# DLRM tower: double-buffered ScalarE one-hots, layer-2 accumulators moved into the gram PSUM banks, and a new interleaving of the four tiles

A Trainium2 kernel in raw Bass, reviewed for correctness before it was run.

## The reference

~~~python
import numpy as np
import jax
import jax.numpy as jnp
def _softmax(x, axis=-1):
    return jax.nn.softmax(x, axis=axis)
def _gelu(x):
    return jax.nn.gelu(x, approximate=True)
def _silu(x):
    return jax.nn.silu(x)
def _sigmoid(x):
    return jax.nn.sigmoid(x)
def _layernorm(x, axis=-1, eps=1e-05):
    m = jnp.mean(x, axis=axis, keepdims=True)
    v = jnp.var(x, axis=axis, keepdims=True)
    return (x - m) / jnp.sqrt(v + eps)
def _scatter_add(tgt, idx, src, axis=0):
    return tgt.at[idx].add(src)
def _segment_sum(src, seg, n):
    return jax.ops.segment_sum(src, seg, n)
kernel_name = 'mk_dlrm_tower_d1_rec_r8_39d510'
def setup_inputs(seed: int=0):
    np.random.seed(seed)
    _w = jnp.asarray
    def _rec_inputs():
        import jax
        import jax.numpy as jnp
        _tk = jax.random.key(seed)
        ids = jnp.stack([jax.random.randint(jax.random.fold_in(_tk, 200 + f), (512,), 0, v, jnp.int32) for f, v in enumerate([1250, 1000, 1000, 125000, 1250, 12500, 1250, 12500, 1250, 1250, 1250, 1250, 1000, 1000, 1000, 12500, 1250, 1250, 1000, 1000, 1250, 12500, 12500, 12500, 1000, 1000])], axis=1)
        tbl_0 = 0.05 * jax.random.normal(jax.random.fold_in(_tk, 500 + 0), (1250, 128), jnp.float32)
        tbl_1 = 0.05 * jax.random.normal(jax.random.fold_in(_tk, 500 + 1), (1000, 128), jnp.float32)
        tbl_2 = 0.05 * jax.random.normal(jax.random.fold_in(_tk, 500 + 2), (1000, 128), jnp.float32)
        tbl_3 = 0.05 * jax.random.normal(jax.random.fold_in(_tk, 500 + 3), (125000, 128), jnp.float32)
        tbl_4 = 0.05 * jax.random.normal(jax.random.fold_in(_tk, 500 + 4), (1250, 128), jnp.float32)
        tbl_5 = 0.05 * jax.random.normal(jax.random.fold_in(_tk, 500 + 5), (12500, 128), jnp.float32)
        tbl_6 = 0.05 * jax.random.normal(jax.random.fold_in(_tk, 500 + 6), (1250, 128), jnp.float32)
        tbl_7 = 0.05 * jax.random.normal(jax.random.fold_in(_tk, 500 + 7), (12500, 128), jnp.float32)
        tbl_8 = 0.05 * jax.random.normal(jax.random.fold_in(_tk, 500 + 8), (1250, 128), jnp.float32)
        tbl_9 = 0.05 * jax.random.normal(jax.random.fold_in(_tk, 500 + 9), (1250, 128), jnp.float32)
        tbl_10 = 0.05 * jax.random.normal(jax.random.fold_in(_tk, 500 + 10), (1250, 128), jnp.float32)
        tbl_11 = 0.05 * jax.random.normal(jax.random.fold_in(_tk, 500 + 11), (1250, 128), jnp.float32)
        tbl_12 = 0.05 * jax.random.normal(jax.random.fold_in(_tk, 500 + 12), (1000, 128), jnp.float32)
        tbl_13 = 0.05 * jax.random.normal(jax.random.fold_in(_tk, 500 + 13), (1000, 128), jnp.float32)
        tbl_14 = 0.05 * jax.random.normal(jax.random.fold_in(_tk, 500 + 14), (1000, 128), jnp.float32)
        tbl_15 = 0.05 * jax.random.normal(jax.random.fold_in(_tk, 500 + 15), (12500, 128), jnp.float32)
        tbl_16 = 0.05 * jax.random.normal(jax.random.fold_in(_tk, 500 + 16), (1250, 128), jnp.float32)
        tbl_17 = 0.05 * jax.random.normal(jax.random.fold_in(_tk, 500 + 17), (1250, 128), jnp.float32)
        tbl_18 = 0.05 * jax.random.normal(jax.random.fold_in(_tk, 500 + 18), (1000, 128), jnp.float32)
        tbl_19 = 0.05 * jax.random.normal(jax.random.fold_in(_tk, 500 + 19), (1000, 128), jnp.float32)
        tbl_20 = 0.05 * jax.random.normal(jax.random.fold_in(_tk, 500 + 20), (1250, 128), jnp.float32)
        tbl_21 = 0.05 * jax.random.normal(jax.random.fold_in(_tk, 500 + 21), (12500, 128), jnp.float32)
        tbl_22 = 0.05 * jax.random.normal(jax.random.fold_in(_tk, 500 + 22), (12500, 128), jnp.float32)
        tbl_23 = 0.05 * jax.random.normal(jax.random.fold_in(_tk, 500 + 23), (12500, 128), jnp.float32)
        tbl_24 = 0.05 * jax.random.normal(jax.random.fold_in(_tk, 500 + 24), (1000, 128), jnp.float32)
        tbl_25 = 0.05 * jax.random.normal(jax.random.fold_in(_tk, 500 + 25), (1000, 128), jnp.float32)
        _rk = jax.random.fold_in(_tk, 7)
        r_dense_features = -0.000520686 + 1.00062 * jax.random.normal(jax.random.fold_in(_rk, 101), (512, 128), jnp.float32)
        W_top1 = 0.0405887 * jax.random.normal(jax.random.fold_in(_tk, 801), (607, 512), jnp.float32)
        W_top2 = 0.0441942 * jax.random.normal(jax.random.fold_in(_tk, 802), (512, 256), jnp.float32)
        W_top3 = 0.0625 * jax.random.normal(jax.random.fold_in(_tk, 803), (256, 1), jnp.float32)
        b_top1 = jnp.zeros((512,), jnp.float32)
        b_top2 = jnp.zeros((256,), jnp.float32)
        return (r_dense_features, ids, tbl_0, tbl_1, tbl_2, tbl_3, tbl_4, tbl_5, tbl_6, tbl_7, tbl_8, tbl_9, tbl_10, tbl_11, tbl_12, tbl_13, tbl_14, tbl_15, tbl_16, tbl_17, tbl_18, tbl_19, tbl_20, tbl_21, tbl_22, tbl_23, tbl_24, tbl_25, W_top1, b_top1, W_top2, b_top2, W_top3)
    r_dense_features, ids, tbl_0, tbl_1, tbl_2, tbl_3, tbl_4, tbl_5, tbl_6, tbl_7, tbl_8, tbl_9, tbl_10, tbl_11, tbl_12, tbl_13, tbl_14, tbl_15, tbl_16, tbl_17, tbl_18, tbl_19, tbl_20, tbl_21, tbl_22, tbl_23, tbl_24, tbl_25, W_top1, b_top1, W_top2, b_top2, W_top3 = _rec_inputs()
    def _L0_rec_setup():
        import jax, jax.numpy as jnp
        import numpy as np
        NUM_SPARSE = 26
        EMBED_DIM = 128
        BATCH = 2048
        key = jax.random.key(seed)
        k1, k2 = jax.random.split(key)
        dense_features = jax.random.normal(k1, (BATCH, EMBED_DIM), dtype=jnp.float32)
        sparse_features = jax.random.normal(k2, (BATCH, NUM_SPARSE, EMBED_DIM), dtype=jnp.float32)
        return {'dense_features': dense_features, 'sparse_features': sparse_features}
    _L0_rec_all = _L0_rec_setup()
    _L0_rec_in = {k: v for k, v in _L0_rec_all.items() if k in ()}
    del _L0_rec_all
    return {'r_dense_features': r_dense_features, 'ids': ids, 'tbl_0': tbl_0, 'tbl_1': tbl_1, 'tbl_2': tbl_2, 'tbl_3': tbl_3, 'tbl_4': tbl_4, 'tbl_5': tbl_5, 'tbl_6': tbl_6, 'tbl_7': tbl_7, 'tbl_8': tbl_8, 'tbl_9': tbl_9, 'tbl_10': tbl_10, 'tbl_11': tbl_11, 'tbl_12': tbl_12, 'tbl_13': tbl_13, 'tbl_14': tbl_14, 'tbl_15': tbl_15, 'tbl_16': tbl_16, 'tbl_17': tbl_17, 'tbl_18': tbl_18, 'tbl_19': tbl_19, 'tbl_20': tbl_20, 'tbl_21': tbl_21, 'tbl_22': tbl_22, 'tbl_23': tbl_23, 'tbl_24': tbl_24, 'tbl_25': tbl_25, 'W_top1': W_top1, 'b_top1': b_top1, 'W_top2': W_top2, 'b_top2': b_top2, 'W_top3': W_top3}
def reference(r_dense_features, ids, tbl_0, tbl_1, tbl_2, tbl_3, tbl_4, tbl_5, tbl_6, tbl_7, tbl_8, tbl_9, tbl_10, tbl_11, tbl_12, tbl_13, tbl_14, tbl_15, tbl_16, tbl_17, tbl_18, tbl_19, tbl_20, tbl_21, tbl_22, tbl_23, tbl_24, tbl_25, W_top1, b_top1, W_top2, b_top2, W_top3):
    import jax
    import jax.numpy as jnp
    def _L0_rec_ref(dense_features, sparse_features):
        import jax, jax.numpy as jnp
        import numpy as np
        NUM_SPARSE = 26
        EMBED_DIM = 128
        BATCH = 2048
        F = NUM_SPARSE + 1
        combined = jnp.concatenate([dense_features[:, None, :], sparse_features], axis=1)
        interactions = jnp.einsum('bfd,bgd->bfg', combined, combined)
        iu, ju = jnp.triu_indices(F, k=1)
        interactions_flat = interactions[:, iu, ju]
        return jnp.concatenate([dense_features, interactions_flat], axis=1)
    e = jnp.stack([tbl_0[ids[:, 0]], tbl_1[ids[:, 1]], tbl_2[ids[:, 2]], tbl_3[ids[:, 3]], tbl_4[ids[:, 4]], tbl_5[ids[:, 5]], tbl_6[ids[:, 6]], tbl_7[ids[:, 7]], tbl_8[ids[:, 8]], tbl_9[ids[:, 9]], tbl_10[ids[:, 10]], tbl_11[ids[:, 11]], tbl_12[ids[:, 12]], tbl_13[ids[:, 13]], tbl_14[ids[:, 14]], tbl_15[ids[:, 15]], tbl_16[ids[:, 16]], tbl_17[ids[:, 17]], tbl_18[ids[:, 18]], tbl_19[ids[:, 19]], tbl_20[ids[:, 20]], tbl_21[ids[:, 21]], tbl_22[ids[:, 22]], tbl_23[ids[:, 23]], tbl_24[ids[:, 24]], tbl_25[ids[:, 25]]], axis=1)
    z = _L0_rec_ref(r_dense_features, e)
    z = z.reshape(z.shape[0], -1)
    h = jnp.concatenate([z, r_dense_features], axis=1)
    h = jnp.maximum(h @ W_top1 + b_top1, 0.0)
    h = jnp.maximum(h @ W_top2 + b_top2, 0.0)
    y = h @ W_top3
    return y
_drawn_inputs = setup_inputs
def setup_inputs(seed=0):
    import zlib
    import numpy as np
    out = dict(_drawn_inputs(seed))
    spreads = {'b_top1': (0.0, 0.1), 'b_top2': (0.0, 0.1)}
    factors = {}
    for name, (base, spread) in spreads.items():
        noise = np.random.default_rng([zlib.crc32(name.encode()), seed]).standard_normal(out[name].shape)
        drawn = base * np.exp(spread * noise) if base else spread * noise
        out[name] = jnp.asarray(drawn.astype(out[name].dtype))
    for name, factor in factors.items():
        out[name] = (out[name] * factor).astype(out[name].dtype)
    return out
~~~

## The kernel before

This version passed the check below.

~~~python
from contextlib import ExitStack
import concourse.bass as bass
from concourse import mybir
F32 = mybir.dt.float32
F32R = mybir.dt.float32r
I32 = mybir.dt.int32
U32 = mybir.dt.uint32
ALU = mybir.AluOpType
ACT = mybir.ActivationFunctionType
def bass_dlrm_tower(nc, ids, dense, tables, small_ids, small_tables, w1_pairs, w1_dense, w2, params, out):
    P = 128
    B, D = dense.shape
    NT = len(tables)
    NL = len(small_tables)
    NP = NL // 2
    F = NT + NL + 1
    TILES = B // P
    LAST = TILES - 1
    SLOT = 32
    NS = P // SLOT
    NQ = P // NS
    HALF = (F - 1) // 2
    KP = w1_pairs.shape[0]
    NKP = w1_pairs.shape[1]
    H1 = w1_pairs.shape[2]
    H2 = w2.shape[2]
    J1, J2 = H1 // P, H2 // P
    GF = 4
    groups = [list(range(a, min(a + GF, NT))) for a in range(0, NT, GF)]
    NG = len(groups)
    QC = 8
    NCH = NQ // QC
    QB = NQ // 2
    KR = 125
    LK = [small_tables[2 * p].shape[0] // KR for p in range(NP)]
    LKMAX = max(LK)
    kinds = sorted(set(LK))
    OH = 3
    ROWS = 3
    WARM, WARM_ON = 4, 6
    NJ = 1 + NL
    ACT_AT = [6, 3] + [1] * (NP - 2)
    assert all(small_tables[i].shape[0] == LK[i // 2] * KR for i in range(NL))
    def onehots_before(p):
        return sum(k - 1 for k in LK[:p])
    def parts_through(p):
        return 4 + 2 * p
    with ExitStack() as ctx:
        def sb(name, shape, dt=F32):
            return ctx.enter_context(nc.sbuf_tensor(name, shape, dt))
        def psum(name, shape):
            return ctx.enter_context(nc.psum_tensor(name, shape, F32))
        def sem(name):
            return ctx.enter_context(nc.semaphore(name))
        ids_sb = sb("ids_sb", [P, TILES, NT], I32)
        x_sb = sb("x_sb", [P, TILES, D])
        rows = sb("rows", [P, ROWS, NT, D])
        small_ids_sb = sb("small_ids_sb", [NL, B], I32)
        small_ids_r = sb("small_ids_r", [NL, B], F32R)
        select = sb("select", [NL, NL], F32R)
        ids_all = sb("ids_all", [P, 2, 2, B])
        featL = sb("featL", [P, TILES, NJ, P])
        table_sb = sb("table_sb", [P, 2, 2, LKMAX, D])
        table_hi = sb("table_hi", [P, 2, 2, LKMAX, D], F32R)
        table_lo = sb("table_lo", [P, 2, 2, LKMAX, D], F32R)
        onehot = sb("onehot", [P, OH, 2, B], F32R)
        onehot_act = sb("onehot_act", [P, 2, B], F32R)
        distance = sb("distance", [P, 2, B])
        row_no_i = sb("row_no_i", [P, len(kinds), LKMAX], I32)
        row_no = sb("row_no", [P, len(kinds), LKMAX])
        neg_row_no = sb("neg_row_no", [P, len(kinds), LKMAX])
        one = sb("one", [P, 1])
        ident = sb("ident", [P, P])
        featT = sb("featT", [P, 2, NQ, NS, SLOT])
        gramT = sb("gramT", [P, F + HALF, SLOT])
        pairs = sb("pairs", [P, 2, F, HALF])
        pairsT = sb("pairsT", [P, 2, NKP, P])
        w1p_sb = sb("w1p_sb", [P, NKP, H1])
        w1d_sb = sb("w1d_sb", [P, 2, H1])
        w2_sb = sb("w2_sb", [P, J1, H2])
        par_sb = sb("par_sb", [P, J1 + J2 + J2])
        h1T = sb("h1T", [P, 2, J1, P])
        h2T = sb("h2T", [P, 2, J2, P])
        y_sb = sb("y_sb", [1, P, TILES])
        w1x = w1d_sb[:, 0, :]
        tr_ps = psum("tr_ps", [P, 2, GF, P])
        gram_ps = psum("gram_ps", [P, 2, 2, 512])
        mlp_ps = psum("mlp_ps", [P, 2, 512])
        ids_in, small_ids_in, x_in = sem("ids_in"), sem("small_ids_in"), sem("x_in")
        w1p_in, w1d_in, w2_in, par_in = sem("w1p_in"), sem("w1d_in"), sem("w2_in"), sem("par_in")
        rows_in = [[sem(f"rows_in_{t}_{g}") for g in range(NG)] for t in range(TILES)]
        first_in = [sem(f"first_in_{n}") for n in range(4)]
        table_in = [None, None] + [sem(f"table_in_{i}") for i in range(2, NL)]
        ident_zero, ident_ready, pad_zero = sem("ident_zero"), sem("ident_ready"), sem("pad_zero")
        iota_done, row_no_ready, one_ready = sem("iota_done"), sem("row_no_ready"), sem("one_ready")
        select_ready, small_ids_cast = sem("select_ready"), sem("small_ids_cast")
        ids_spread, ids_ready, ids_ready_dve = sem("ids_spread"), sem("ids_ready"), sem("ids_ready_dve")
        hi_ready, lo_ready = sem("hi_ready"), sem("lo_ready")
        onehot_made, onehot_used = sem("onehot_made"), sem("onehot_used")
        distance_made, act_onehot_made = sem("distance_made"), sem("act_onehot_made")
        act_onehot_used = sem("act_onehot_used")
        lookup_stored, joined = sem("lookup_stored"), sem("joined")
        x_turned, x_stored, w1x_ready = sem("x_turned"), sem("x_stored"), sem("w1x_ready")
        tr_done, tr_stored = sem("tr_done"), sem("tr_stored")
        gram_done, gramT_ready = sem("gram_done"), sem("gramT_ready")
        pairs_ready, pairsT_done, pairsT_ready = sem("pairs_ready"), sem("pairsT_done"), sem("pairsT_ready")
        h1_done, h1_ready = sem("h1_done"), sem("h1_ready")
        h2_done, h2_ready = sem("h2_done"), sem("h2_ready")
        y_done, y_ready, y_out = sem("y_done"), sem("y_ready"), sem("y_out")
        def h1_block(t, j):
            if t == LAST:
                return (tr_ps[:, 0, 0, :], tr_ps[:, 1, 0, :], gram_ps[:, 0, 0, 0:P], gram_ps[:, 0, 1, 0:P])[j]
            return mlp_ps[:, j % 2, (j // 2) * P:(j // 2 + 1) * P]
        def pairs_block(t, c):
            if t == LAST:
                return (mlp_ps[0:KP, 1, 0:P], gram_ps[0:KP, 1, 0, 0:P], gram_ps[0:KP, 1, 1, 0:P])[c]
            return gram_ps[0:KP, t % 2, 0, c * P:(c + 1) * P]
        def y_block(t):
            return gram_ps[0:1, t % 2, 1, 0:P]
        def turn(t, g):
            return t * NG + g
        block = ctx.enter_context(nc.Block())
        PARTS = (slice(0, KR // 16 * 16), slice(KR // 16 * 16, KR))
        @block.sync
        def _(sp):
            def first_half(h, m):
                k = LK[0] // 2
                src = small_tables[m].rearrange("(p k) d -> p k d", p=KR)
                for part in PARTS:
                    sp.dma_start(table_sb[part, 0, m, h * k:(h + 1) * k, :],
                                 src[part, h * k:(h + 1) * k, :]).then_inc(first_in[2 * h + m], 16)
            def table(i):
                p = i // 2
                if p >= 2:
                    sp.wait_ge(lo_ready, parts_through(p - 2))
                src = small_tables[i].rearrange("(p k) d -> p k d", p=KR)
                for part in PARTS:
                    sp.dma_start(table_sb[part, p % 2, i % 2, 0:LK[p], :], src[part]).then_inc(table_in[i], 16)
            sp.dma_start(ids_sb[:, :, :], ids.rearrange("(p t) f -> p t f", t=TILES)).then_inc(ids_in, 16)
            sp.dma_start(small_ids_sb[:, :], small_ids).then_inc(small_ids_in, 16)
            for h in range(2):
                for m in range(2):
                    first_half(h, m)
            table(2)
            table(3)
            sp.dma_start(x_sb[:, :, :], dense.rearrange("(p t) d -> p t d", t=TILES)).then_inc(x_in, 16)
            for i in range(4, NL):
                table(i)
            sp.dma_start(par_sb[:, :], params).then_inc(par_in, 16)
            sp.dma_start(w1d_sb[:, :, :], w1_dense).then_inc(w1d_in, 16)
            sp.dma_start(w1p_sb[0:KP, :, :], w1_pairs).then_inc(w1p_in, 16)
            sp.dma_start(w2_sb[:, :, :], w2).then_inc(w2_in, 16)
            sp.wait_ge(y_ready, TILES)
            sp.dma_start(out.rearrange("(a p t) o -> a p (t o)", a=1, t=TILES), y_sb[:, :, :]).then_inc(y_out, 16)
            sp.wait_ge(y_out, 16)
        @block.gpsimd
        def _(pool):
            nc.gpsimd.memset(ident[:, :], 0.0).then_inc(ident_zero, 1)
            pool.wait_ge(ident_zero, 1)
            nc.gpsimd.affine_select(out=ident[:, :], in_=ident[:, :], compare_op=ALU.not_equal, fill=1.0,
                                    base=0, pattern=[[-1, P]], channel_multiplier=1).then_inc(ident_ready, 1)
            for m, n in enumerate(kinds):
                last = nc.gpsimd.iota(row_no_i[:, m, :], pattern=[[1, LKMAX]], base=0, channel_multiplier=n)
            last.then_inc(iota_done, 1)
            pool.wait_ge(ids_in, 16)
            for t in range(TILES):
                for g, fs in enumerate(groups):
                    if t >= ROWS:
                        pool.wait_ge(tr_done, turn(t - ROWS, g) + 1)
                    for f in fs:
                        pool.indirect_dma_start(
                            out=rows[:, t % ROWS, f, :], out_offset=None, in_=tables[f][:, :],
                            in_offset=bass.IndirectOffsetOnAxis(ap=ids_sb[:, t, f:f + 1].bitcast(U32), axis=0),
                        ).then_inc(rows_in[t][g], 16)
        @block.scalar
        def _(act):
            def first_high(h, m):
                k = LK[0] // 2
                act.wait_ge(first_in[2 * h + m], 32)
                nc.scalar.copy(table_hi[0:KR, 0, m, h * k:(h + 1) * k, :],
                               table_sb[0:KR, 0, m, h * k:(h + 1) * k, :]).then_inc(hi_ready, 1)
            def high_part(p, m):
                act.wait_ge(table_in[2 * p + m], 32)
                if p >= 2:
                    act.wait_ge(onehot_used, onehots_before(p - 1))
                nc.scalar.copy(table_hi[0:KR, p % 2, m, 0:LK[p], :],
                               table_sb[0:KR, p % 2, m, 0:LK[p], :]).then_inc(hi_ready, 1)
            def spread_ids(p):
                act.wait_ge(ids_spread, p + 1)
                if p >= 2:
                    act.wait_ge(onehot_used, onehots_before(p - 1))
                nc.scalar.copy(ids_all[0:KR, p % 2, :, :], mlp_ps[0:KR, :, :]).then_inc(ids_ready, 1)
            def last_onehot(p):
                k, kind = LK[p] - 1, kinds.index(LK[p])
                act.wait_ge(ids_ready, p + 1)
                if p >= 1:
                    act.wait_ge(act_onehot_used, p)
                nc.scalar.activation(distance[0:KR, :, :], ids_all[0:KR, p % 2, :, :], ACT.Abs,
                                     bias=neg_row_no[0:KR, kind, k:k + 1]).then_inc(distance_made, 1)
                act.wait_ge(distance_made, p + 1)
                nc.scalar.activation(onehot_act[0:KR, :, :], distance[0:KR, :, :], ACT.Relu, scale=-1.0,
                                     bias=one[0:KR, :]).then_inc(act_onehot_made, 1)
            def store_lookups(p):
                act.wait_ge(onehot_used, onehots_before(p + 1))
                for m in range(2):
                    nc.scalar.copy(featL[:, :, 1 + 2 * p + m, :],
                                   gram_ps[:, p % 2, m, :].rearrange("d (t p) -> d t p", t=TILES)).then_inc(lookup_stored, 1)
            def features(t, g):
                n = turn(t, g)
                fs = groups[g]
                act.wait_ge(tr_done, n + 1)
                if t >= 2 and g == 0:
                    act.wait_ge(gram_done, NCH * (t - 1))
                dst = featT[:, t % 2, :, :, NJ + fs[0]:NJ + fs[-1] + 1].rearrange("d q s f -> d f s q")
                src = tr_ps[:, n % 2, 0:len(fs), :].rearrange("d f (s q) -> d f s q", s=NS)
                nc.scalar.copy(dst, src).then_inc(tr_stored, 1)
            def hidden1(t, js):
                if t >= 2 and js[0] == 0:
                    act.wait_ge(h2_done, J2 * (t - 1))
                for j in js:
                    act.wait_ge(h1_done, t * J1 + j + 1)
                    nc.scalar.activation(h1T[:, t % 2, j, :], h1_block(t, j), ACT.Relu,
                                         bias=par_sb[:, j:j + 1]).then_inc(h1_ready, 1)
            def hidden2(t):
                if t >= 2:
                    act.wait_ge(y_done, t - 1)
                for j in range(J2):
                    act.wait_ge(h2_done, t * J2 + j + 1)
                    nc.scalar.activation(h2T[:, t % 2, j, :], mlp_ps[:, j, 0:P], ACT.Relu,
                                         bias=par_sb[:, J1 + j:J1 + j + 1]).then_inc(h2_ready, 1)
            def result(t):
                act.wait_ge(y_done, t + 1)
                nc.scalar.copy(y_sb[0:1, :, t], y_block(t)).then_inc(y_ready, 1)
            act.wait_ge(ids_spread, 1)
            nc.scalar.copy(ids_all[0:KR, 0, 0, :], mlp_ps[0:KR, 0, :]).then_inc(ids_ready, 1)
            for h in range(2):
                for m in range(2):
                    first_high(h, m)
            act.wait_ge(ids_ready_dve, 1)
            act.wait_ge(row_no_ready, 2)
            act.wait_ge(one_ready, 1)
            last_onehot(0)
            for p in range(NP):
                if p + 1 < NP:
                    high_part(p + 1, 0)
                    high_part(p + 1, 1)
                    spread_ids(p + 1)
                    last_onehot(p + 1)
                if p == 1:
                    act.wait_ge(x_turned, 1)
                    nc.scalar.copy(featL[:, :, 0, :], tr_ps[:, 0, :, :]).then_inc(x_stored, 1)
                if p >= 1:
                    store_lookups(p - 1)
                if p == NP - 1:
                    for g in range(NG):
                        features(0, g)
            store_lookups(NP - 1)
            act.wait_ge(par_in, 16)
            for g in range(NG):
                features(1, g)
            hidden1(0, (0, 1, 2, 3))
            hidden2(0)
            features(2, 0)
            result(0)
            hidden1(1, (0, 1))
            features(2, 1)
            hidden1(1, (2, 3))
            features(2, 2)
            hidden2(1)
            features(2, 3)
            result(1)
            features(3, 0)
            hidden1(2, (0, 1))
            features(3, 1)
            hidden1(2, (2, 3))
            hidden2(2)
            features(3, 2)
            result(2)
            features(3, 3)
            hidden1(3, (0, 1, 2, 3))
            hidden2(3)
            result(3)
        @block.vector
        def _(dve):
            def first_low(h, m):
                k = LK[0] // 2
                part = (slice(0, KR), 0, m, slice(h * k, (h + 1) * k))
                dve.wait_ge(hi_ready, 2 * h + m + 1)
                nc.vector.tensor_tensor(table_lo[part], table_sb[part], table_hi[part].bitcast(F32),
                                        ALU.subtract).then_inc(lo_ready, 1)
            def low_part(p, m):
                part = (slice(0, KR), p % 2, m, slice(0, LK[p]))
                dve.wait_ge(hi_ready, parts_through(p - 1) + m + 1)
                if p >= 2:
                    dve.wait_ge(onehot_used, onehots_before(p - 1))
                nc.vector.tensor_tensor(table_lo[part], table_sb[part], table_hi[part].bitcast(F32),
                                        ALU.subtract).then_inc(lo_ready, 1)
            def onehots(p, k):
                n = onehots_before(p) + k
                if n >= OH:
                    dve.wait_ge(onehot_used, n - OH + 1)
                nc.vector.tensor_scalar(onehot[0:KR, n % OH, :, :], ids_all[0:KR, p % 2, :, :],
                                        row_no[0:KR, kinds.index(LK[p]), k:k + 1], None,
                                        ALU.is_equal).then_inc(onehot_made, 1)
            def arrange_pairs(t):
                dve.wait_ge(gram_done, NCH * (t + 1))
                src = gram_ps[:, t % 2, :, 0:QB * F].rearrange("p b (q g) -> p g b q", g=F)
                nc.vector.transpose(gramT[:, 0:F, :].rearrange("p g (b q) -> p g b q", b=2), src).then_inc(gramT_ready, 1)
                dve.wait_ge(gramT_ready, 2 * t + 1)
                if t >= 2:
                    dve.wait_ge(pairsT_done, NKP * (t - 1))
                flat = gramT[:, :, :].rearrange("p g f -> p (g f)")
                FC = F // NKP
                for c in range(NKP):
                    if c > 0:
                        dve.wait_ge(gramT_ready, 2 * t + 2)
                    diag = bass.AP(flat.tensor, flat.offset + SLOT + c * FC * (SLOT + 1),
                                   [list(flat.ap[0]), [SLOT + 1, FC], [SLOT, HALF]])
                    nc.vector.tensor_copy(pairs[:, t % 2, c * FC:(c + 1) * FC, :], diag).then_inc(pairs_ready, 1)
                    if c == 0:
                        nc.vector.transpose(gramT[:, F:F + HALF, :].rearrange("p g (b q) -> p g b q", b=2),
                                            src[:, 0:HALF]).then_inc(gramT_ready, 1)
            def pairs_turned(t):
                if t >= 2:
                    dve.wait_ge(h1_done, J1 * (t - 1))
                for c in range(NKP):
                    dve.wait_ge(pairsT_done, NKP * t + (c + 1 if t == LAST else NKP))
                    nc.vector.tensor_copy(pairsT[0:KP, t % 2, c, :], pairs_block(t, c)).then_inc(pairsT_ready, 1)
            def join(t, fs, tables_stored):
                dve.wait_ge(x_stored, 1)
                dve.wait_ge(lookup_stored, tables_stored)
                if t >= 2:
                    dve.wait_ge(gram_done, NCH * (t - 1))
                dst = featT[:, t % 2, :, :, fs].rearrange("d q s f -> d f s q")
                nc.vector.tensor_copy(dst, featL[:, t, fs, :].rearrange("d f (s q) -> d f s q", s=NS)).then_inc(joined, 1)
            nc.vector.memset(one[:, :], 1.0).then_inc(one_ready, 1)
            nc.vector.memset(featT[:, :, :, :, F:SLOT], 0.0).then_inc(pad_zero, 1)
            dve.wait_ge(ident_ready, 1)
            nc.vector.tensor_copy(select[:, :], ident[0:NL, 0:NL]).then_inc(select_ready, 1)
            dve.wait_ge(iota_done, 1)
            nc.vector.tensor_copy(row_no[:, :, :], row_no_i[:, :, :]).then_inc(row_no_ready, 1)
            nc.vector.tensor_scalar(neg_row_no[:, :, :], row_no_i[:, :, :], -1.0, None,
                                    ALU.mult).then_inc(row_no_ready, 1)
            dve.wait_ge(small_ids_in, 16)
            nc.vector.tensor_copy(small_ids_r[:, :], small_ids_sb[:, :]).then_inc(small_ids_cast, 1)
            dve.wait_ge(ids_spread, 1)
            nc.vector.tensor_copy(ids_all[0:KR, 0, 1, :], mlp_ps[0:KR, 1, :]).then_inc(ids_ready_dve, 1)
            dve.wait_ge(ids_ready_dve, 1)
            dve.wait_ge(ids_ready, 1)
            dve.wait_ge(row_no_ready, 2)
            onehots(0, 0)
            first_low(0, 0)
            first_low(0, 1)
            onehots(0, 1)
            onehots(0, 2)
            first_low(1, 0)
            first_low(1, 1)
            for p in range(NP):
                if p >= 1:
                    dve.wait_ge(ids_ready, p + 1)
                for k in range(3 if p == 0 else 0, LK[p] - 1):
                    if p + 1 < NP and k in (3, 5):
                        low_part(p + 1, (k - 3) // 2)
                    onehots(p, k)
            join(0, slice(0, NJ - 2), NL - 2)
            join(0, slice(NJ - 2, NJ), NL)
            join(1, slice(0, NJ), NL)
            dve.wait_ge(w1d_in, 16)
            nc.vector.tensor_tensor(w1x, w1d_sb[:, 0, :], w1d_sb[:, 1, :], ALU.add).then_inc(w1x_ready, 1)
            arrange_pairs(0)
            pairs_turned(0)
            join(2, slice(0, NJ), NL)
            arrange_pairs(1)
            pairs_turned(1)
            join(3, slice(0, NJ), NL)
            arrange_pairs(2)
            pairs_turned(2)
            arrange_pairs(3)
            pairs_turned(3)
        @block.tensor
        def _(pe):
            def spread(p):
                if p >= 1:
                    pe.wait_ge(ids_ready, p)
                if p == 1:
                    pe.wait_ge(ids_ready_dve, 1)
                for m in range(2):
                    one_table = select[:, 2 * p + m:2 * p + m + 1]
                    every_row = bass.AP(one_table.tensor, one_table.offset, [list(one_table.ap[0]), [0, KR]])
                    last = nc.tensor.matmul(mlp_ps[0:KR, m, :], every_row, small_ids_r[:, :], start=True, stop=True)
                last.then_inc(ids_spread, 1)
            def product(p, m, part, k, rows_of_k, start=False, stop=False):
                return nc.tensor.matmul(gram_ps[:, p % 2, m, :], part[0:KR, p % 2, m, k, :], rows_of_k[0:KR, m, :],
                                        start=start, stop=stop)
            def lookups(p, k, first, stop):
                if k < LK[p] - 1:
                    n = onehots_before(p) + k
                    pe.wait_ge(onehot_made, n + 1)
                    rows_of_k = onehot[:, n % OH, :, :]
                else:
                    pe.wait_ge(act_onehot_made, p + 1)
                    rows_of_k = onehot_act[:, :, :]
                if p == 0:
                    h = k // (LK[0] // 2)
                    for m in range(2):
                        pe.wait_ge(hi_ready, 2 * h + m + 1)
                        product(p, m, table_hi, k, rows_of_k, start=first)
                    for m in range(2):
                        pe.wait_ge(lo_ready, 2 * h + m + 1)
                        last = product(p, m, table_lo, k, rows_of_k, stop=stop)
                else:
                    for m in range(2):
                        if first:
                            pe.wait_ge(hi_ready, parts_through(p - 1) + m + 1)
                            pe.wait_ge(lo_ready, parts_through(p - 1) + m + 1)
                        product(p, m, table_hi, k, rows_of_k, start=first)
                        last = product(p, m, table_lo, k, rows_of_k, stop=stop)
                if k == LK[p] - 1:
                    last.then_inc(act_onehot_used, 1)
                else:
                    last.then_inc(onehot_used, 1)
            def turn_features(t, g):
                n = turn(t, g)
                pe.wait_ge(rows_in[t][g], 16 * len(groups[g]))
                if n >= 2:
                    pe.wait_ge(tr_stored, n - 1)
                for i, f in enumerate(groups[g]):
                    last = nc.tensor.transpose(tr_ps[:, n % 2, i, :], rows[:, t % ROWS, f, :], ident[:, :])
                last.then_inc(tr_done, 1)
            def gram(t, cs=range(NCH)):
                if cs[0] == 0:
                    pe.wait_ge(joined, t + 2)
                    pe.wait_ge(tr_stored, turn(t, NG - 1) + 1)
                    if t >= 2:
                        pe.wait_ge(pairsT_ready, NKP * (t - 1))
                        pe.wait_ge(y_ready, t - 1)
                for c in cs:
                    for q in range(c * QC, (c + 1) * QC):
                        for s in range(NS):
                            own = featT[:, t % 2, q, s, :]
                            last = nc.tensor.matmul(gram_ps[SLOT * s:SLOT * (s + 1), t % 2, q // QB,
                                                            (q % QB) * F:(q % QB + 1) * F],
                                                    own, own[:, 0:F], start=True, stop=True)
                    last.then_inc(gram_done, 1)
            def turn_pairs(t):
                pe.wait_ge(gramT_ready, 2 * (t + 1))
                flat = pairs[:, t % 2, :, :].rearrange("p f k -> p (f k)")
                for c in range(NKP):
                    pe.wait_ge(pairs_ready, NKP * t + c + 1)
                    nc.tensor.transpose(pairs_block(t, c), flat[:, c * KP:(c + 1) * KP],
                                        ident[:, :]).then_inc(pairsT_done, 1)
            def layer1_dense(t, j):
                nc.tensor.matmul(h1_block(t, j), w1x[:, j * P:(j + 1) * P], featL[:, t, 0, :], start=True, stop=False)
            def layer1_pairs(t, j, c):
                last = nc.tensor.matmul(h1_block(t, j), w1p_sb[0:KP, c, j * P:(j + 1) * P],
                                        pairsT[0:KP, t % 2, c, :], start=False, stop=(c == NKP - 1))
                if c == NKP - 1:
                    last.then_inc(h1_done, 1)
            def layer1(t, js):
                if js[0] == 0:
                    pe.wait_ge(pairsT_ready, NKP * (t + 1))
                    if t >= 1:
                        pe.wait_ge(h2_ready, J2 * t)
                for j in js:
                    if j >= 2:
                        pe.wait_ge(h1_ready, t * J1 + j - 1)
                    layer1_dense(t, j)
                    for c in range(NKP):
                        layer1_pairs(t, j, c)
            def layer1_last(t):
                for c in range(NKP):
                    pe.wait_ge(pairsT_ready, NKP * t + c + 1)
                    for j in range(J1):
                        layer1_pairs(t, j, c)
            def layer2_product(t, j, c):
                last = nc.tensor.matmul(mlp_ps[:, j, 0:P], w2_sb[:, c, j * P:(j + 1) * P],
                                        h1T[:, t % 2, c, :], start=(c == 0), stop=(c == J1 - 1))
                if c == J1 - 1:
                    last.then_inc(h2_done, 1)
            def layer2(t):
                for j in range(J2):
                    pe.wait_ge(h1_ready, t * J1 + J1 - 1 + j)
                    for c in range(J1):
                        if j == 0 and c == J1 - 1:
                            pe.wait_ge(h1_ready, (t + 1) * J1)
                        layer2_product(t, j, c)
            def layer2_last(t):
                pe.wait_ge(h2_ready, J2 * t)
                for c in range(J1):
                    pe.wait_ge(h1_ready, t * J1 + c + 1)
                    for j in range(J2):
                        layer2_product(t, j, c)
            def layer3(t):
                for c in range(J2):
                    pe.wait_ge(h2_ready, t * J2 + c + 1)
                    last = nc.tensor.matmul(y_block(t), par_sb[:, J1 + J2 + c:J1 + J2 + c + 1],
                                            h2T[:, t % 2, c, :], start=(c == 0), stop=(c == J2 - 1))
                last.then_inc(y_done, 1)
            pe.wait_ge(ident_ready, 1)
            for i in range(WARM):
                nc.tensor.matmul(gram_ps[:, 1, 1, 0:P], ident[:, :], ident[:, :], start=True, stop=True)
            pe.wait_ge(select_ready, 1)
            pe.wait_ge(small_ids_cast, 1)
            spread(0)
            for i in range(WARM_ON):
                nc.tensor.matmul(gram_ps[:, 1, 1, 0:P], ident[:, :], ident[:, :], start=True, stop=True)
            for p in range(NP):
                if p >= 2:
                    pe.wait_ge(lookup_stored, 2 * (p - 1))
                chunks = list(range(LK[p] - 1))
                chunks.insert(ACT_AT[p], LK[p] - 1)
                for i, k in enumerate(chunks):
                    if i == 1 and p + 1 < NP:
                        spread(p + 1)
                    if p == 1 and i == 2:
                        pe.wait_ge(x_in, 16)
                        for t in range(TILES):
                            last = nc.tensor.transpose(tr_ps[:, 0, t, :], x_sb[:, t, :], ident[:, :])
                        last.then_inc(x_turned, 1)
                    if p == NP - 1 and i % 2 == 0 and i // 2 < NG:
                        if i == 0:
                            pe.wait_ge(x_stored, 1)
                        turn_features(0, i // 2)
                    lookups(p, k, first=(i == 0), stop=(i == LK[p] - 1))
            pe.wait_ge(pad_zero, 1)
            pe.wait_ge(lookup_stored, NL)
            gram(0)
            for g in range(NG):
                turn_features(1, g)
            turn_pairs(0)
            gram(1)
            pe.wait_ge(w1x_ready, 1)
            pe.wait_ge(w1p_in, 16)
            pe.wait_ge(w2_in, 16)
            pe.wait_ge(par_in, 16)
            layer1(0, (0, 1, 2, 3))
            turn_pairs(1)
            layer2(0)
            turn_features(2, 0)
            layer3(0)
            layer1(1, (0, 1))
            turn_features(2, 1)
            layer1(1, (2, 3))
            turn_features(2, 2)
            layer2(1)
            turn_features(2, 3)
            layer3(1)
            gram(2)
            turn_features(3, 0)
            turn_pairs(2)
            layer1(2, (0, 1))
            turn_features(3, 1)
            layer1(2, (2, 3))
            layer2(2)
            turn_features(3, 2)
            layer3(2)
            turn_features(3, 3)
            gram(3)
            pe.wait_ge(pairsT_ready, NKP * LAST)
            pe.wait_ge(y_ready, LAST)
            for j in range(J1):
                layer1_dense(LAST, j)
            turn_pairs(LAST)
            layer1_last(LAST)
            layer2_last(LAST)
            layer3(LAST)
def kernel(**inputs):
    import numpy as np
    import concourse.bacc as bacc
    from concourse.bass_utils import run_bass_kernel_spmd
    P = 128
    NT = 26
    SMALL = (8, 4)
    F = NT + 1
    HALF = (F - 1) // 2
    D = inputs["r_dense_features"].shape[1]
    w1 = np.asarray(inputs["W_top1"])
    H1 = w1.shape[1]
    H2 = inputs["W_top2"].shape[1]
    size = [inputs[f"tbl_{f}"].shape[0] for f in range(NT)]
    small = [f for n, count in zip(sorted(set(size)), SMALL) for f in [f for f in range(NT) if size[f] == n][:count]]
    large = [f for f in range(NT) if f not in small]
    NL = len(small)
    slots = [0] + [1 + f for f in small + large]
    place = np.zeros((F, F), np.int64)
    iu, ju = np.triu_indices(F, k=1)
    place[iu, ju] = place[ju, iu] = D + np.arange(len(iu))
    order = np.array([place[slots[f], slots[(f + k) % F]] for f in range(F) for k in range(1, HALF + 1)])
    KP = F * HALF // 3
    w1_pairs = w1[order].reshape(3, KP, H1).transpose(1, 0, 2)
    w1_dense = np.stack([w1[0:D], w1[D + len(iu):]], axis=1)
    w2 = np.asarray(inputs["W_top2"]).reshape(-1, P, H2).transpose(1, 0, 2)
    params = np.concatenate([np.asarray(inputs[k]).reshape(-1, P).T for k in ("b_top1", "b_top2", "W_top3")], axis=1)
    ids = np.asarray(inputs["ids"])
    B = ids.shape[0]
    small_ids = ids[:, small].reshape(P, B // P, NL).transpose(2, 1, 0).reshape(NL, B)
    data = {"ids": ids[:, large], "small_ids": small_ids, "dense": inputs["r_dense_features"], "w1_pairs": w1_pairs,
            "w1_dense": w1_dense, "w2": w2, "params": params}
    data.update({f"tbl_{i}": inputs[f"tbl_{i}"] for i in range(NT)})
    nc = bacc.Bacc("TRN2", target_bir_lowering=False, num_devices=1)
    arrays, aps = {}, {}
    for name, a in data.items():
        a = np.ascontiguousarray(a)
        arrays[f"in_{name}"] = a
        aps[name] = nc.dram_tensor(f"in_{name}", a.shape, mybir.dt.from_np(a.dtype), kind="ExternalInput").ap()
    out = nc.dram_tensor("out_y", (B, 1), F32, kind="ExternalOutput").ap()
    bass_dlrm_tower(nc, aps["ids"], aps["dense"], [aps[f"tbl_{i}"] for i in large],
                    aps["small_ids"], [aps[f"tbl_{i}"] for i in small], aps["w1_pairs"], aps["w1_dense"], aps["w2"], aps["params"], out)
    r = run_bass_kernel_spmd(nc, [arrays], core_ids=[0])
    return r.results[0]["out_y"]
~~~

## The change

The change removes waits between the engines. The ScalarE-built one-hot gets two buffers and computes its distance in place, so it can be prepared one table pair ahead. The second-layer sums of tiles 0 to 2 move from `mlp_ps` into free columns of the gram banks, so layer 1 of the next tile need not wait for the previous tile's layer-2 evacuation. Feature transposes, gram chunks and layers are then reordered on TensorE and ScalarE, and the low parts on VectorE, to fill the gaps.

~~~diff
--- before.py
+++ after.py
@@ -38,9 +38,9 @@
     OH = 3
     ROWS = 3
     WARM, WARM_ON = 4, 6
     NJ = 1 + NL
-    ACT_AT = [6, 3] + [1] * (NP - 2)
+    ACT_AT = [6] + [3] * (NP - 1)
     assert all(small_tables[i].shape[0] == LK[i // 2] * KR for i in range(NL))
     def onehots_before(p):
         return sum(k - 1 for k in LK[:p])
     def parts_through(p):
@@ -63,10 +63,9 @@
         table_sb = sb("table_sb", [P, 2, 2, LKMAX, D])
         table_hi = sb("table_hi", [P, 2, 2, LKMAX, D], F32R)
         table_lo = sb("table_lo", [P, 2, 2, LKMAX, D], F32R)
         onehot = sb("onehot", [P, OH, 2, B], F32R)
-        onehot_act = sb("onehot_act", [P, 2, B], F32R)
-        distance = sb("distance", [P, 2, B])
+        onehot_act = sb("onehot_act", [P, 2, 2, B], F32R)
         row_no_i = sb("row_no_i", [P, len(kinds), LKMAX], I32)
         row_no = sb("row_no", [P, len(kinds), LKMAX])
         neg_row_no = sb("neg_row_no", [P, len(kinds), LKMAX])
         one = sb("one", [P, 1])
@@ -114,10 +113,14 @@
         def pairs_block(t, c):
             if t == LAST:
                 return (mlp_ps[0:KP, 1, 0:P], gram_ps[0:KP, 1, 0, 0:P], gram_ps[0:KP, 1, 1, 0:P])[c]
             return gram_ps[0:KP, t % 2, 0, c * P:(c + 1) * P]
+        def h2_block(t, j):
+            if t == LAST:
+                return mlp_ps[:, j, 0:P]
+            return (gram_ps[:, t % 2, 0, 3 * P:4 * P], gram_ps[:, t % 2, 1, P:2 * P])[j]
         def y_block(t):
-            return gram_ps[0:1, t % 2, 1, 0:P]
+            return gram_ps[0:1, t % 2, 0, 0:P]
         def turn(t, g):
             return t * NG + g
         block = ctx.enter_context(nc.Block())
         PARTS = (slice(0, KR // 16 * 16), slice(KR // 16 * 16, KR))
@@ -192,14 +195,15 @@
                 nc.scalar.copy(ids_all[0:KR, p % 2, :, :], mlp_ps[0:KR, :, :]).then_inc(ids_ready, 1)
             def last_onehot(p):
                 k, kind = LK[p] - 1, kinds.index(LK[p])
                 act.wait_ge(ids_ready, p + 1)
-                if p >= 1:
-                    act.wait_ge(act_onehot_used, p)
-                nc.scalar.activation(distance[0:KR, :, :], ids_all[0:KR, p % 2, :, :], ACT.Abs,
+                if p >= 2:
+                    act.wait_ge(act_onehot_used, p - 1)
+                distance = onehot_act[0:KR, p % 2, :, :]
+                nc.scalar.activation(distance, ids_all[0:KR, p % 2, :, :], ACT.Abs,
                                      bias=neg_row_no[0:KR, kind, k:k + 1]).then_inc(distance_made, 1)
                 act.wait_ge(distance_made, p + 1)
-                nc.scalar.activation(onehot_act[0:KR, :, :], distance[0:KR, :, :], ACT.Relu, scale=-1.0,
+                nc.scalar.activation(onehot_act[0:KR, p % 2, :, :], distance.bitcast(F32), ACT.Relu, scale=-1.0,
                                      bias=one[0:KR, :]).then_inc(act_onehot_made, 1)
             def store_lookups(p):
                 act.wait_ge(onehot_used, onehots_before(p + 1))
                 for m in range(2):
@@ -225,9 +229,9 @@
                 if t >= 2:
                     act.wait_ge(y_done, t - 1)
                 for j in range(J2):
                     act.wait_ge(h2_done, t * J2 + j + 1)
-                    nc.scalar.activation(h2T[:, t % 2, j, :], mlp_ps[:, j, 0:P], ACT.Relu,
+                    nc.scalar.activation(h2T[:, t % 2, j, :], h2_block(t, j), ACT.Relu,
                                          bias=par_sb[:, J1 + j:J1 + j + 1]).then_inc(h2_ready, 1)
             def result(t):
                 act.wait_ge(y_done, t + 1)
                 nc.scalar.copy(y_sb[0:1, :, t], y_block(t)).then_inc(y_ready, 1)
@@ -239,13 +243,15 @@
             act.wait_ge(ids_ready_dve, 1)
             act.wait_ge(row_no_ready, 2)
             act.wait_ge(one_ready, 1)
             last_onehot(0)
+            spread_ids(1)
             for p in range(NP):
                 if p + 1 < NP:
                     high_part(p + 1, 0)
                     high_part(p + 1, 1)
-                    spread_ids(p + 1)
+                    if p >= 1:
+                        spread_ids(p + 1)
                     last_onehot(p + 1)
                 if p == 1:
                     act.wait_ge(x_turned, 1)
                     nc.scalar.copy(featL[:, :, 0, :], tr_ps[:, 0, :, :]).then_inc(x_stored, 1)
@@ -258,26 +264,24 @@
             act.wait_ge(par_in, 16)
             for g in range(NG):
                 features(1, g)
             hidden1(0, (0, 1, 2, 3))
+            features(2, 0)
             hidden2(0)
-            features(2, 0)
+            features(2, 1)
+            hidden1(1, (0, 1, 2, 3))
             result(0)
-            hidden1(1, (0, 1))
-            features(2, 1)
-            hidden1(1, (2, 3))
             features(2, 2)
             hidden2(1)
             features(2, 3)
             result(1)
             features(3, 0)
-            hidden1(2, (0, 1))
             features(3, 1)
-            hidden1(2, (2, 3))
+            hidden1(2, (0, 1, 2, 3))
+            features(3, 2)
             hidden2(2)
-            features(3, 2)
+            features(3, 3)
             result(2)
-            features(3, 3)
             hidden1(3, (0, 1, 2, 3))
             hidden2(3)
             result(3)
         @block.vector
@@ -354,14 +358,17 @@
             onehots(0, 1)
             onehots(0, 2)
             first_low(1, 0)
             first_low(1, 1)
-            for p in range(NP):
-                if p >= 1:
-                    dve.wait_ge(ids_ready, p + 1)
-                for k in range(3 if p == 0 else 0, LK[p] - 1):
-                    if p + 1 < NP and k in (3, 5):
-                        low_part(p + 1, (k - 3) // 2)
+            for k in range(3, LK[0] - 1):
+                onehots(0, k)
+            for p in range(1, NP):
+                dve.wait_ge(ids_ready, p + 1)
+                for k in range(LK[p] - 1):
+                    if p == 1 and k in (2, 3):
+                        low_part(1, k - 2)
+                    if p + 1 < NP and k in (4, 6):
+                        low_part(p + 1, (k - 4) // 2)
                     onehots(p, k)
             join(0, slice(0, NJ - 2), NL - 2)
             join(0, slice(NJ - 2, NJ), NL)
             join(1, slice(0, NJ), NL)
@@ -398,9 +405,9 @@
                     pe.wait_ge(onehot_made, n + 1)
                     rows_of_k = onehot[:, n % OH, :, :]
                 else:
                     pe.wait_ge(act_onehot_made, p + 1)
-                    rows_of_k = onehot_act[:, :, :]
+                    rows_of_k = onehot_act[:, p % 2, :, :]
                 if p == 0:
                     h = k // (LK[0] // 2)
                     for m in range(2):
                         pe.wait_ge(hi_ready, 2 * h + m + 1)
@@ -458,12 +465,10 @@
                     last.then_inc(h1_done, 1)
             def layer1(t, js):
                 if js[0] == 0:
                     pe.wait_ge(pairsT_ready, NKP * (t + 1))
-                    if t >= 1:
-                        pe.wait_ge(h2_ready, J2 * t)
                 for j in js:
-                    if j >= 2:
+                    if t * J1 + j >= 2:
                         pe.wait_ge(h1_ready, t * J1 + j - 1)
                     layer1_dense(t, j)
                     for c in range(NKP):
                         layer1_pairs(t, j, c)
@@ -472,9 +477,9 @@
                     pe.wait_ge(pairsT_ready, NKP * t + c + 1)
                     for j in range(J1):
                         layer1_pairs(t, j, c)
             def layer2_product(t, j, c):
-                last = nc.tensor.matmul(mlp_ps[:, j, 0:P], w2_sb[:, c, j * P:(j + 1) * P],
+                last = nc.tensor.matmul(h2_block(t, j), w2_sb[:, c, j * P:(j + 1) * P],
                                         h1T[:, t % 2, c, :], start=(c == 0), stop=(c == J1 - 1))
                 if c == J1 - 1:
                     last.then_inc(h2_done, 1)
             def layer2(t):
@@ -484,9 +489,8 @@
                         if j == 0 and c == J1 - 1:
                             pe.wait_ge(h1_ready, (t + 1) * J1)
                         layer2_product(t, j, c)
             def layer2_last(t):
-                pe.wait_ge(h2_ready, J2 * t)
                 for c in range(J1):
                     pe.wait_ge(h1_ready, t * J1 + c + 1)
                     for j in range(J2):
                         layer2_product(t, j, c)
@@ -521,41 +525,44 @@
                         if i == 0:
                             pe.wait_ge(x_stored, 1)
                         turn_features(0, i // 2)
                     lookups(p, k, first=(i == 0), stop=(i == LK[p] - 1))
+            turn_features(1, 0)
+            turn_features(1, 1)
             pe.wait_ge(pad_zero, 1)
             pe.wait_ge(lookup_stored, NL)
-            gram(0)
-            for g in range(NG):
-                turn_features(1, g)
+            gram(0, (0, 1))
+            turn_features(1, 2)
+            gram(0, (2,))
+            turn_features(1, 3)
+            gram(0, (3,))
+            gram(1, (0, 1))
             turn_pairs(0)
-            gram(1)
+            gram(1, (2, 3))
             pe.wait_ge(w1x_ready, 1)
             pe.wait_ge(w1p_in, 16)
             pe.wait_ge(w2_in, 16)
             pe.wait_ge(par_in, 16)
             layer1(0, (0, 1, 2, 3))
             turn_pairs(1)
+            turn_features(2, 0)
             layer2(0)
-            turn_features(2, 0)
+            turn_features(2, 1)
+            layer1(1, (0, 1, 2, 3))
             layer3(0)
-            layer1(1, (0, 1))
-            turn_features(2, 1)
-            layer1(1, (2, 3))
             turn_features(2, 2)
             layer2(1)
             turn_features(2, 3)
             layer3(1)
             gram(2)
             turn_features(3, 0)
+            turn_features(3, 1)
             turn_pairs(2)
-            layer1(2, (0, 1))
-            turn_features(3, 1)
-            layer1(2, (2, 3))
+            layer1(2, (0, 1, 2, 3))
+            turn_features(3, 2)
             layer2(2)
-            turn_features(3, 2)
+            turn_features(3, 3)
             layer3(2)
-            turn_features(3, 3)
             gram(3)
             pe.wait_ge(pairsT_ready, NKP * LAST)
             pe.wait_ge(y_ready, LAST)
             for j in range(J1):
~~~

## The check

The check is the build for the chip, then a run in the instruction-level simulator with its race detector on. The run must end, and the outputs must be finite and agree with the reference within bounds. The ways it can end:

A. it passes
B. a data race: two accesses to the same memory (SBUF, PSUM or DRAM) that nothing orders, a PSUM bank conflict among them
C. a semaphore race: a wait that different increments can meet, or an increment or clear that is not ordered with a wait and can change what the wait sees
D. deadlock or hang: instructions wait on each other for ever, whether the build finds the cycle, the simulator stops, or the run times out
E. NaN or inf turns up in an output or on the way
F. wrong values: finite, but they differ from the reference by more than the check allows
G. a read of memory that was never written or still holds another tile's data, or an access out of bounds
H. the build refuses the kernel: no space, an operand or instruction that the hardware rules do not allow, or a check of the builder such as low-precision accumulation
I. the chip stops the program with an error

## The review, before the run

Sizes: NL=12, NP=6, LK=[8,8,8,8,10,10], NT=14, NG=4, NKP=3, J1=4, J2=2, four tiles.

**PSUM banks, the riskiest area.** The Trainium skill's PSUM page says that two engines on one bank and quadrant collide even at different columns, so whole banks must be ordered.
- `h2_block(t,0)` shares bank (t%2,0) with `pairs_block` and `y_block`. `h2_block(t,1)` is in (t%2,1).
- Before `layer2(t)` writes, `layer1(t)` has waited `pairsT_ready >= 3(t+1)` and `turn_pairs(t)` has waited `gramT_ready >= 2(t+1)`. VectorE is therefore finished with both banks.
- `layer3(t)` writes y into (t%2,0) only after `h2_ready >= 2t+1`. ScalarE may then still be reading j=1, which is in the other bank. This is why y moved to bank 0.
- `gram(2)` waits `y_ready >= 1` and `gram(3)` waits 2. The h2 reads are covered by the `h2_ready` waits in `layer3`.
- Without the old `h2_ready` wait, `layer1` relies on `h1_ready >= t*J1 + j - 1`. For t=1 this gives 3, 4, 5, 6. Each value covers the previous reader of bank j%2.
- `layer2_last` also lost its wait. Bank 0 of `mlp_ps` was last read by `hidden1(2)`, and `layer2(2)` waited `h1_ready >= 12`. Bank 1 held `pairs_block(3,0)`, covered by `pairsT_ready >= 10`.
- The last tile's h1 blocks reuse (0,0) and (0,1). These are free after `y_ready >= 3` and the h2 waits in `layer3(2)`.
- No `start=True` hits a bank with an open group. `layer2` finishes j=0 before j=1, and the last tile's interleaved groups sit in separate banks.

**One-hot buffer.**
- `last_onehot(p)` waits `act_onehot_used >= p-1`, which means pair p-2 is consumed. That is the right count for two buffers.
- Abs then Relu in place is ordered by `distance_made`. TensorE waits for `act_onehot_made`, raised only by Relu.
- Float32r rounding of the distance is harmless. Zero stays zero, and any integer of at least 1 still gives Relu(1-d)=0. Both writers produce float32r for the matmul.
- SBUF use is unchanged: 8 KiB per partition replaces 4+4.

**Lookup phase and deadlock.**
- The first lookup of pair 1 needs `lo_ready >= 6`, and `low_part(1,1)` now runs at k=3 of pair 1. Before it, `onehots(1,2)` needs only `onehot_used >= 7`, which pair 0 supplies. `onehots(1,3)`, which needs 8, comes after `low_part(1,1)`. There is no cycle.
- `low_part(p+1)` at k=4 and 6 needs `high_part(p+1)`, which waits only for pair p-1 and its DMA. The DMA waits on `lo_ready` 4, 6, 8, 10 are all met in time.
- The early `spread_ids(1)` needs `ids_spread >= 2`, which comes from chunk 1 of pair 0. `ids_all[1]` is fresh then.
- With ACT_AT 6 or 3, the last chunk in order is still a VectorE one. `onehot_used >= onehots_before(p+1)` therefore still marks the end of the pair.

**Tail order.**
- `turn_features` n waits `tr_stored >= n-1`. The ScalarE `features` calls follow the same order n=0..15.
- Matching the lists: tf(2,0), layer2(0), tf(2,1), layer1(1), layer3(0) on TensorE against features(2,0), hidden2(0), features(2,1), hidden1(1), result(0). Tile 2 matches likewise. No ScalarE wait needs TensorE work queued behind a wait on a later ScalarE step.
- `gram(0,(0,1))`, `(2,)` and `(3,)` raise `gram_done` to 4 before `gram(1)` starts. `gram(1,(0,1))` carries the entry waits, `joined >= 3` and `tr_stored >= 8`.

**Reused SBUF.** h1T is guarded by `h2_done >= 2(t-1)`, h2T by `y_done >= t-1`, pairsT by `h1_done >= 4(t-1)`, and featT by `gram_done >= 4(t-1)`. All still hold in the new order. Each compute semaphore that the change touches is raised by a single engine.

The least trusted place is the shared bank (t%2,0), holding pairs, h2 and y in turn. Every handover there has a wait.

Chances: A 92%, B 3%, C 1%, D 1%, E 0.5%, F 1%, G 0.5%, H 0.7%, I 0.3%.
Forecast: A

## The result

The version passed the check.

## An earlier try

An earlier version of this change failed with a data race:

~~~text
PsumBankConflict: PSUM bank conflict (core 0): Activation READ(gram_ps) and the earlier PE WRITE(gram_ps) both use PSUM bank 5, partitions 0-31, and nothing orders them: the earlier instruction is PE instruction #589 and engine Activation is only synchronized with PE instructions through #586. Two engines may not access one 2048-byte PSUM bank within the same 32-partition quadrant at the same time, reads included and whether or not their bytes overlap (here partitions 0-0 on PE and 0-127 on Activation): the bank is one single-ported RAM per partition and the hardware does not arbitrate. On trn2 the NEFF runs to completion and NRT reports TRAINIUM_NC_ERROR_TYPE_PSUM_COLLISION (NRT_EXEC_COMPLETED_WITH_ERR, code 1004), a colliding read can return corrupted data and a colliding Activation or DVE write is mostly dropped; measured for every pairing of a PE write, an Activation read or write and a DVE read or write in one block, clean across quadrants and across banks. Order the two with a semaphore wait, or put them on different banks. (neuron-cc's scheduler fences such pairs, in a pass concourse does not run; Tile serializes the accesses to each PSUM bank.)
[cut]
~~~

From that version to this one:

~~~diff
--- before.py
+++ after.py
@@ -119,7 +119,7 @@
                 return mlp_ps[:, j, 0:P]
             return (gram_ps[:, t % 2, 0, 3 * P:4 * P], gram_ps[:, t % 2, 1, P:2 * P])[j]
         def y_block(t):
-            return gram_ps[0:1, t % 2, 1, 0:P]
+            return gram_ps[0:1, t % 2, 0, 0:P]
         def turn(t, g):
             return t * NG + g
         block = ctx.enter_context(nc.Block())
~~~

## Which parts matter

Each of these was run through the same check:

- the change without its part at lines 273 to 402 (from `hidden1(2, (0, 1))`) of the kernel before: was refused by the build ("AssertionError: matmul output free dimension mismatch: expected 1024 (rhs free dimension), but got 512 /   line 385, in bass_dlrm_tower: @block.tensor /   line 526, in _: lookups(p, k, first=(i == 0), stop=(i == LK[p] - 1))")
- the change without its part at lines 462 to 488 (from `if t >= 1:`) of the kernel before: gave wrong values ("output 0 (512, 1): relative error 1.075e+01 (under 2e-2 is asked for); farthest at (246, 0): -18.08007049560547 for 0.06215927004814148")

## Why

**The y row and the layer-2 sums.** This is the place an earlier try decides. That version differed only in `y_block`, which lay in bank (t%2,1) with `h2_block(t,1)`, and the check reported a conflict on bank 5. `tr_ps` fills banks 0 and 1 and `gram_ps` banks 2 to 5, so bank 5 is `gram_ps[:,1,1]`.

`layer3` writes y for c=0 after `pe.wait_ge(h2_ready, t * J2 + c + 1)`, which is `h2_ready >= 2t+1`. That proves only that `h2_block(t,0)` has been read. ScalarE may still be reading `h2_block(t,1)`.

For t=1, `layer2(1)` is followed by `turn_features(2, 3)`, then `layer3(1)`. The transposes wait for `tr_stored >= 10`, which `features(2,1)` meets before `hidden2(1)`. Nothing else orders the pair. The message fits: two transposes in group 3 separate PE #586 from #589.

For t=0 the old placement was ordered anyway. `layer1(1)` stands before `layer3(0)` and at j=2 waits for `h1_ready >= 5`, which ScalarE raises after `hidden2(0)`.

With `gram_ps[0:1, t % 2, 0, 0:P]`, y of tiles 0 to 2 follows `h2_block(t,0)` in its bank, so the same wait is the right one. The pairs blocks there were read earlier: `layer1(t)` waits for `pairsT_ready >= 3(t+1)`. The next user, `gram(t+2)` for t=0 and 1 and the last tile's `layer1_dense` for t=2, waits for `y_ready >= t+1`.

**Writer and reader of h2.** Both sides must name the same block. With the part at lines 462 to 488 left out, TensorE kept writing `mlp_ps` while ScalarE read `h2_block`, and the run gave wrong values. The worst row, 246, is p=61, t=2 under `"(a p t) o -> a p (t o)"`. It lies in a tile whose h2 should be in the gram banks.

**Dropped waits on `h2_ready`.** `layer1` needed one while h2 shared the `mlp_ps` banks with h1. Now `layer2(t)` waits for all four h1 reads before `layer1(t+1)` starts. The new `t * J1 + j >= 2` waits at j=0 and 1 are thus already met in this order. In `layer2_last`, bank 0 is freed by `layer2(2)` having waited for `h1_ready >= 12`, and bank 1 by `pairsT_ready >= 10`.

**ScalarE one-hots.** `last_onehot(p)` waits for `act_onehot_used >= p-1`, so pair p-2, the last user of buffer p%2, is consumed. Waiting for p-2 would not by itself show that. In this order `high_part(p, 0)`, earlier on ScalarE, also waits for `onehot_used >= onehots_before(p - 1)`, which the last chunk of pair p-2 raises, so the buffer is covered twice. Abs and Relu in place are ordered by `distance_made`, and TensorE waits for the Relu alone. Leaving the indexing out, together with the new VectorE loop and the end of the new ScalarE order, made the build refuse a free size of 1024 against 512; that run shows that the layout and its reader belong together, nothing about ordering.

**Low parts inside pair 1.** In VectorE order, `low_part(1, 1)` comes just before `onehots(1, 3)`, whose wait is `onehot_used >= 8`. That count needs the first chunk of pair 1, which on TensorE waits for `lo_ready >= 6`. With the low part one step later, at k=4, VectorE would stop at `onehots(1, 3)` and TensorE at that chunk, for ever (not run).

**End-of-pair count.** `onehot_used >= onehots_before(p+1)` means the whole pair is done only while a VectorE chunk comes last. ACT_AT of 6 or 3 keeps it so.

**Not settled.** No run tests the dropped waits, the two-buffer count or the new tile order one by one. These rest on the pass of the whole and on reading.

## On a chip

The Trainium skill's PSUM page says the hardware does not arbitrate bank collisions, so freedom from such collisions on a chip rests on the same semaphore waits that the detector accepted. Nothing shown settles the chip's rounding of `Abs` written as float32r, nor whether the new order is faster.

## The review in hindsight

The call was right. The deciding step was: "`layer3(t)` writes y into (t%2,0) only after `h2_ready >= 2t+1`. ScalarE may then still be reading j=1, which is in the other bank." That is exactly the conflict which the earlier try hit with y in bank (t%2,1). The count for pair 1, with `low_part(1,1)` before `onehots(1,3)`, also excluded a possible deadlock with numbers.

Two steps were thinner. "The DMA waits on `lo_ready` 4, 6, 8, 10 are all met in time" was stated without a count. The h1 values "3, 4, 5, 6" were presented as the cover for bank reuse, although at j=0 and 1 the earlier `layer2(0)` wait for `h1_ready >= 4` already gives it.

## What to carry to other kernels

When a result moves into a PSUM bank that another engine still drains in pieces, compare the new writer's first wait with every piece in that bank; disjoint columns do not help. A wait for the first piece does not show that a later piece has been read, so find the wait that covers each piece in the bank. Do this for every trip, since a neighbouring wait may order one tile by chance and leave the next one open. When a buffer moves, change writer and reader together: a half-moved buffer gave finite wrong values here.
